# Node numbers for the duplicate-matching matrix: one bf16-coded int16 value in place of a high and a low bf16 part

A Trainium2 kernel in raw Bass, reviewed for correctness before it was run.

## The reference

~~~python
import numpy as np
import jax
import jax.numpy as jnp
def _softmax(x, axis=-1):
    return jax.nn.softmax(x, axis=axis)
def _gelu(x):
    return jax.nn.gelu(x, approximate=True)
def _silu(x):
    return jax.nn.silu(x)
def _sigmoid(x):
    return jax.nn.sigmoid(x)
def _layernorm(x, axis=-1, eps=1e-05):
    m = jnp.mean(x, axis=axis, keepdims=True)
    v = jnp.var(x, axis=axis, keepdims=True)
    return (x - m) / jnp.sqrt(v + eps)
def _scatter_add(tgt, idx, src, axis=0):
    return tgt.at[idx].add(src)
def _segment_sum(src, seg, n):
    return jax.ops.segment_sum(src, seg, n)
kernel_name = 'mk_gnn_resnorm_d1_gnn_r8_35aaa1'
def setup_inputs(seed: int=0):
    np.random.seed(seed)
    _w = jnp.asarray
    def _rec_inputs():
        import jax
        import jax.numpy as jnp
        _gk = jax.random.key(seed)
        x = -0.0005121 + 1.001 * jax.random.normal(jax.random.fold_in(_gk, 1), (6250, 64), jnp.float32)
        src = jax.random.randint(jax.random.fold_in(_gk, 2), (200000,), 0, 6250, jnp.int32)
        dst = jax.random.randint(jax.random.fold_in(_gk, 3), (200000,), 0, 6250, jnp.int32)
        _o = jnp.argsort(dst, stable=True)
        src = src[_o]
        dst = dst[_o]
        edge_attr_64 = -9.77346e-05 + 0.999888 * jax.random.normal(jax.random.fold_in(_gk, 12), (200000, 64), jnp.float32)
        return (x, src, dst, edge_attr_64)
    x, src, dst, edge_attr_64 = _rec_inputs()
    def _L0_gnn_setup():
        import jax, jax.numpy as jnp
        import numpy as np
        N_NODES = 6250
        N_EDGES = 100000
        D_EDGE = 64
        D_NODE = 64
        D_IN = 2 * D_EDGE + D_NODE
        D_HID = 256
        D_OUT = 64
        key = jax.random.key(seed)
        ks = jax.random.split(key, 6)
        node_feat = jax.random.normal(ks[0], (N_NODES, D_NODE), dtype=jnp.float32)
        edge_feat = jax.random.normal(ks[1], (N_EDGES, D_EDGE), dtype=jnp.float32)
        senders = jax.random.randint(ks[2], (N_EDGES,), 0, N_NODES, dtype=jnp.int32)
        receivers = jax.random.randint(ks[3], (N_EDGES,), 0, N_NODES, dtype=jnp.int32)
        W1 = jax.random.normal(ks[4], (D_IN, D_HID), dtype=jnp.float32) * (1.0 / np.sqrt(D_IN))
        b1 = jnp.zeros((D_HID,), dtype=jnp.float32)
        W2 = jax.random.normal(ks[5], (D_HID, D_OUT), dtype=jnp.float32) * (1.0 / np.sqrt(D_HID))
        b2 = jnp.zeros((D_OUT,), dtype=jnp.float32)
        return {'node_feat': node_feat, 'edge_feat': edge_feat, 'senders': senders, 'receivers': receivers, 'W1': W1, 'b1': b1, 'W2': W2, 'b2': b2}
    _L0_gnn_all = _L0_gnn_setup()
    _L0_gnn_in = {k: v for k, v in _L0_gnn_all.items() if k in ('W1', 'b1', 'W2', 'b2')}
    del _L0_gnn_all
    return {'x': x, 'src': src, 'dst': dst, 'edge_attr_64': edge_attr_64, 'L0_gnn_W1': _L0_gnn_in['W1'], 'L0_gnn_b1': _L0_gnn_in['b1'], 'L0_gnn_W2': _L0_gnn_in['W2'], 'L0_gnn_b2': _L0_gnn_in['b2']}
def reference(x, src, dst, edge_attr_64, L0_gnn_W1, L0_gnn_b1, L0_gnn_W2, L0_gnn_b2):
    import jax
    import jax.numpy as jnp
    def _L0_gnn_ref(node_feat, edge_feat, senders, receivers, W1, b1, W2, b2):
        import jax, jax.numpy as jnp
        import numpy as np
        N_NODES = 6250
        N_EDGES = 100000
        D_EDGE = 64
        D_NODE = 64
        D_IN = 2 * D_EDGE + D_NODE
        D_HID = 256
        D_OUT = 64
        in_agg = jax.ops.segment_sum(edge_feat, receivers, num_segments=N_NODES)
        out_agg = jax.ops.segment_sum(edge_feat, senders, num_segments=N_NODES)
        to_updater = jnp.concatenate([in_agg, out_agg, node_feat], axis=1)
        h = jax.nn.relu(to_updater @ W1 + b1)
        return h @ W2 + b2
    x = _layernorm(x + _L0_gnn_ref(x, edge_attr_64, src, dst, L0_gnn_W1, L0_gnn_b1, L0_gnn_W2, L0_gnn_b2), axis=-1)
    return x
_drawn_inputs = setup_inputs
def setup_inputs(seed=0):
    import zlib
    import numpy as np
    out = dict(_drawn_inputs(seed))
    spreads = {'L0_gnn_b1': (0.0, 0.355), 'L0_gnn_b2': (0.0, 0.281)}
    factors = {}
    for name, (base, spread) in spreads.items():
        noise = np.random.default_rng([zlib.crc32(name.encode()), seed]).standard_normal(out[name].shape)
        drawn = base * np.exp(spread * noise) if base else spread * noise
        out[name] = jnp.asarray(drawn.astype(out[name].dtype))
    for name, factor in factors.items():
        out[name] = (out[name] * factor).astype(out[name].dtype)
    return out
~~~

## The kernel before

This version passed the check below.

Parts that the change does not touch are left out, as marked.

~~~python
from contextlib import ExitStack
import concourse.bass as bass
from concourse import mybir
from concourse.alu_op_type import AluOpType as ALU
N_NODES = 6250
N_EDGES = 200000
D = 64
D_HID = 256
P = 128
EPS = 1e-05
COLS = 16
QUAD = 4
QUADS = COLS // QUAD
CHUNK = P * COLS
N_CHUNKS = -(-N_EDGES // CHUNK)
LAST_EDGES = N_EDGES - (N_CHUNKS - 1) * CHUNK
LAST_PARTS = LAST_EDGES // COLS
PAD = CHUNK - LAST_EDGES
PAIRS = N_CHUNKS // 2
assert N_CHUNKS % 2 == 0 and LAST_EDGES % COLS == 0 and PAD <= LAST_EDGES
OUT_TABLES = 4
TABLE_ROWS = 6400
SPARE = N_NODES
ZERO_TIMES = 5
assert TABLE_ROWS >= N_NODES + P and TABLE_ROWS % P == 0
NT = N_NODES // P
N_TILES = NT + 1
REST = N_NODES - NT * P
GT = 4
assert NT % (2 * GT) == 0
SHARE = 5
SHARE_FROM = COLS - SHARE
GROUP_BLOCKS = 7
GROUP_NODES = GROUP_BLOCKS * P
NODE_GROUPS = -(-N_NODES // GROUP_NODES)
UNITS = 4
SHARE_CHUNKS = N_CHUNKS - 2 - NODE_GROUPS * UNITS
SHARE_PAIRS = SHARE_CHUNKS // 2
UNIT_TILES = SHARE_CHUNKS // UNITS
SLOT_W = 3 * D + 2
OH_BUFS = 6
assert SHARE_CHUNKS % 2 == 0 and SHARE_CHUNKS % UNITS == 0
assert NODE_GROUPS * GROUP_NODES <= TABLE_ROWS
ALL_TABLES = OUT_TABLES + 1
POW = 60
def build(nc, x, src, dst, edges, w1, b1, w2, b2, consts, out):
    fp32 = mybir.dt.float32
    bf16 = mybir.dt.bfloat16
    i32 = mybir.dt.int32
    ACT = mybir.ActivationFunctionType
    AX = mybir.AxisListType
    fp16 = mybir.dt.float16
    out_tab = nc.dram_tensor("out_tables", (ALL_TABLES * TABLE_ROWS, D), fp32, kind="Internal").ap()
    slot_tab = nc.dram_tensor("slot_tiles", (NODE_GROUPS, P, SHARE_CHUNKS * SLOT_W), bf16, kind="Internal").ap()
    in_tab = nc.dram_tensor("in_table", (TABLE_ROWS, D), fp32, kind="Internal").ap()
    with ExitStack() as ctx:
        def sb(name, shape, dt=fp32):
            return ctx.enter_context(nc.sbuf_tensor(name, shape, dt))
        def ps(name, shape):
            return ctx.enter_context(nc.psum_tensor(name, shape, fp32))
        def sem(name):
            return ctx.enter_context(nc.semaphore(name))
# ... lines 63 to 75 left out
        ones_bf = sb("ones_bf", [P, P], bf16)
        slot = sb("slot", [P, SHARE_CHUNKS + 1, SHARE])
        share_nodes = sb("share_nodes", [P, SHARE_CHUNKS, SHARE, 2], bf16)
        fullest = sb("fullest", [P, 1])
        spare_row = sb("spare_row", [P, 1])
        ident_bf = sb("ident_bf", [P, P], bf16)
        ones = sb("ones", [P, P])
        zeros = sb("zeros", [P, 1, TABLE_ROWS // P // ZERO_TIMES * D])
        rows_i = [None, sb("rows_i1", [N_CHUNKS, CHUNK], i32)]
        part_i = sb("part_i", [N_CHUNKS, CHUNK], i32)
        rows_hi = [sb(f"rows_hi{n}", [N_CHUNKS, CHUNK], bf16) for n in range(2)]
        rows_lo = [sb(f"rows_lo{n}", [N_CHUNKS, CHUNK], bf16) for n in range(2)]
        cols_f = [sb(f"cols_f{n}", [P, N_CHUNKS, COLS]) for n in range(2)]
        lowest = sb("lowest", [N_CHUNKS, 1])
        highest = sb("highest", [N_CHUNKS, 1])
        wide = sb("wide", [N_CHUNKS, 1])
        diag = sb("diag", [N_CHUNKS, N_CHUNKS])
        base = sb("base", [P, N_CHUNKS])
        off_base = sb("off_base", [P, N_CHUNKS])
        win_at = sb("win_at", [1, 1 + N_CHUNKS], i32)
        shift = sb("shift", [P, 1])
        flag_i = sb("flag_i", [P, 1], i32)
        feat = [sb(f"feat{b}", [P, COLS, D]) for b in range(2)]
        rest = [sb(f"rest{b}", [P, COLS, D]) for b in range(2)]
        parts = [sb(f"parts{b}", [P, COLS, 1 + SLOT_W], bf16) for b in range(2)]
        iota_bf = sb("iota_bf", [P, P], bf16)
        same = [sb(f"same{b}", [P, QUAD, P], bf16) for b in range(2)]
# ... lines 103 to 110 left out
        with ExitStack() as early:
            def sb_early(name, shape, dt=fp32):
                return early.enter_context(nc.sbuf_tensor(name, shape, dt))
# ... lines 114 to 122 left out
        with ExitStack() as middle:
            def sb_middle(name, shape, dt=fp32):
                return middle.enter_context(nc.sbuf_tensor(name, shape, dt))
# ... lines 126 to 131 left out
        with ExitStack() as late:
            def sb_late(name, shape, dt=fp32):
                return late.enter_context(nc.sbuf_tensor(name, shape, dt))
# ... lines 135 to 156 left out
        s_xz = sem("s_xz")
        s_one = sem("s_one")
        s_zero = sem("s_zero")
        s_pad = sem("s_pad")
        s_pre = sem("s_pre")
        s_tp = sem("s_tp")
        s_te = sem("s_te")
        s_b = sem("s_b")
        s_f = [sem(f"s_f{n}") for n in range(2)]
        s_lo_rows = sem("s_lo_rows")
        s_hi_rows = sem("s_hi_rows")
        s_feat = [sem(f"s_feat{b}") for b in range(2)]
        s_hi = sem("s_hi")
        s_rest = sem("s_rest")
        s_mid = sem("s_mid")
        s_lo = sem("s_lo")
        s_nodes = sem("s_nodes")
        s_same = sem("s_same")
        s_hot = sem("s_hot")
        s_rel = sem("s_rel")
# ... lines 177 to 206 left out
        GROUPS = NT // GT
# ... lines 208 to 221 left out
        s_o = sem("s_o")
        s_y = sem("s_y")
        s_yb = sem("s_yb")
        s_st = sem("s_st")
        s_ag = sem("s_ag")
        s_mv = sem("s_mv")
        s_rs = sem("s_rs")
        s_ln = sem("s_ln")
        s_out = sem("s_out")
        PRE_FLAG = 24
        W_LOADS = 5
        block = ctx.enter_context(nc.Block())
        class Mode:
            def __init__(self, n, cols=COLS, window=False, share=False, sums=False, only=0):
                self.n, self.cols, self.window, self.share, self.sums, self.only = n, cols, window, share, sums, only
                self.quads = [(QUAD * q, min(QUAD, cols - QUAD * q)) for q in range(-(-cols // QUAD))]
        SHARING = Mode(0, SHARE_FROM, window=True, share=True)
        SUMMING = Mode(0, window=True, sums=True)
        PLAIN = Mode(0, window=True)
        BY_DST = Mode(1)
        SHARE_BY_SRC = Mode(0, only=SHARE_FROM)
        SHARE_QUADS = len(SHARING.quads)
# ... lines 244 to 248 left out
        def main_loop(e, pair, before_group=None, after_group=None):
# ... lines 250 to 252 left out
                if before_group:
                    before_group(g)
                with e.Fori(0, UNITS // 2) as k:
                    pair(g * (UNITS // 2) + k + SHARE_PAIRS, SUMMING, (g, k))
                if after_group:
                    after_group(g)
            pair(PAIRS - 1, PLAIN, None)
        row_view = [v[0:(N_CHUNKS - 1) * CHUNK].rearrange("(c k) -> c k", k=CHUNK) for v in (src, dst)]
        ROUNDS = -(-NODE_GROUPS // 2)
        PRE_RANKS = 19
        def unit_tiles(q):
            return range(UNIT_TILES * q // QUADS, UNIT_TILES * (q + 1) // QUADS)
        TB = 5
        TBATCH = [(n, a, min(a + TB, COLS)) for n in range(2) for a in range(0, COLS, TB)]
        BATCHES = len(TBATCH) // 2
        def tiles_of(t, g, lead=0):
            if isinstance(g, int) and g == GROUPS:
                return t[lead + NT * P:lead + (NT + 1) * P, :]
            return t[bass.ds(g * (GT * P) + lead, GT * P), :].rearrange("(p t) d -> p (t d)", t=GT)
        def tiles_in(g):
            return 1 if isinstance(g, int) and g == GROUPS else GT
        def tile_cols(t, g, n):
            return t[:, bass.ds(g * GT, n), :]
        def all_groups(e, group):
            with e.Fori(0, GROUPS // 2 - 1) as j:
# ... lines 278 to 282 left out
        def _(e):
            for n, v in enumerate((src, dst)):
                full = (N_CHUNKS - 1) // 16 * 16
                e.dma_start(rows_i[n][0:full, :], row_view[n][0:full, :]).then_inc(s_row[n], 16)
                e.dma_start(rows_i[n][full:N_CHUNKS - 1, :], row_view[n][full:, :]).then_inc(s_row[n], 16)
                last = v[(N_CHUNKS - 1) * CHUNK:N_EDGES].rearrange("(a k) -> a k", a=1)
                e.dma_start(rows_i[n][N_CHUNKS - 1:N_CHUNKS, 0:LAST_EDGES], last).then_inc(s_row[n], 16)
                e.dma_start(rows_i[n][N_CHUNKS - 1:N_CHUNKS, LAST_EDGES:CHUNK],
                            last[:, LAST_EDGES - PAD:LAST_EDGES]).then_inc(s_row[n], 16)
            def load_chunks(pair, first_chunk, last_pair):
                for b in range(2):
                    c = first_chunk + b
                    e.wait_ge(s_rest, c + 1)
                    if last_pair and b == 1:
                        e.wait_ge(s_pad, 1 if first_chunk == N_CHUNKS - 2 else 2)
                        e.dma_start(feat[b][0:LAST_PARTS, :, :],
                                    edges[(N_CHUNKS - 1) * CHUNK:N_EDGES, :].rearrange(
                                        "(p j) d -> p j d", j=COLS)).then_inc(s_feat[b], 16)
                    else:
                        at = (2 * pair + b) * CHUNK
                        e.dma_start(feat[b][:, :, :],
                                    edges[bass.ds(at, CHUNK), :].rearrange(
                                        "(p j) d -> p j d", j=COLS)).then_inc(s_feat[b], 16)
            def load_pair(i, mode, at):
                if mode is not SUMMING:
# ... lines 308 to 324 left out
            load_pair(PAIRS - 1, PLAIN, None)
            e.wait_ge(s_pre, PRE_FLAG)
            again = e.value_load(flag_i[0:1, 0:1], min_val=0, max_val=1)
            with e.If(again > 0):
# ... lines 329 to 333 left out
                with e.Fori(0, N_TILES) as i:
                    e.wait_ge(s_ina, i + 1)
                    e.dma_start(in_now[:, :], in_tab[bass.ds(i * P, P), :]).then_inc(s_inl, 16)
            def load_group(g, b):
                n = tiles_in(g)
# ... lines 339 to 357 left out
        def _(e):
# ... lines 359 to 370 left out
            def add_chunk(c, b, mode):
                e.wait_ge(s_tgt, c + 1)
                for t in range(mode.cols):
                    if t % QUAD == 0:
                        e.wait_ge(s_ev, quad_no(c, mode) + t // QUAD + 3)
                    at = bass.IndirectOffsetOnAxis(ap=target[b][:, t:t + 1], axis=0)
                    if mode.window:
# ... lines 378 to 385 left out
                        e.indirect_dma_start(out_tab, at, payload[b][:, t, :], None,
                                             element_offset=k * TABLE_ROWS * D, compute_op=ALU.add).then_inc(s_tab[k], 16)
                    else:
                        e.wait_ge(s_in, 16 * (COLS * (c - N_CHUNKS) + t + 1))
                        e.nop(nofuse=True)
                        e.indirect_dma_start(in_tab if mode is BY_DST else out_tab, at, payload[b][:, t, :], None,
                                             compute_op=ALU.add).then_inc(s_in, 16)
                    if t in (QUAD - 1, 2 * QUAD - 1):
                        e.sem_inc(s_free, 1)
# ... lines 395 to 398 left out
            for k in range(OUT_TABLES):
                e.wait_ge(s_tab[k], 16 * (uses(k, COLS) * (N_CHUNKS - SHARE_CHUNKS) + uses(k, SHARE_FROM) * SHARE_CHUNKS + 1))
            e.wait_ge(s_pre, PRE_FLAG)
            again = e.value_load(flag_i[0:1, 0:1], min_val=0, max_val=1)
            with e.If(again > 0):
# ... lines 404 to 406 left out
                with e.Fori(2 * PAIRS, 2 * PAIRS + SHARE_PAIRS) as i:
                    add_pair(i, SHARE_BY_SRC, None)
                e.wait_ge(s_in, 16 * (COLS * (N_CHUNKS + SHARE_CHUNKS) + 1))
                e.sem_inc(s_ina, 1)
            e.sem_inc(s_agg, 1)
            def group(j, g, b):
                e.wait_ge(s_ag, g + 1)
                e.nop(nofuse=True)
                e.tensor_tensor(rstd[:, 0:tiles_in(g)], var_eps[:, 0:tiles_in(g)], minus_half[:, 0:tiles_in(g)],
                                ALU.pow).then_inc(s_rs, 1)
            all_groups(e, group)
        @block.scalar
        def _(e):
            e.dma_start(cst[:, :], consts).then_inc(s_cst, 16)
            e.wait_ge(s_pre, 1)
            e.sem_inc(s_ev, 2)
            for n in range(2):
                e.wait_ge(s_row[n], 64)
                e.activation(rows_f[n][:, :], rows_i[n][:, :], ACT.Copy).then_inc(s_f[n], 1)
                if n == 0:
                    e.wait_ge(s_pre, 2)
                    e.activation(rows_hi[0][:, :], part_i[:, :], ACT.Copy).then_inc(s_hi_rows, 1)
            for w, (n, a, z) in enumerate(TBATCH):
                e.wait_ge(s_tp, w + 1)
                e.activation(cols_f[n][:, :, a:z].rearrange("p c j -> p j c"),
                             bank[w % 4][:, 0:(z - a) * N_CHUNKS].rearrange("p (j c) -> p j c", c=N_CHUNKS),
                             ACT.Copy).then_inc(s_te, 1)
            e.dma_start(w1io[:, :], w1[0:2 * D, :]).then_inc(s_w, 16)
            e.dma_start(w1x[:, :], w1[2 * D:3 * D, :]).then_inc(s_w, 16)
            e.dma_start(w2s[:, :, 0:D], w2.rearrange("(a p) n -> p a n", p=P)).then_inc(s_w, 16)
            with nc.allow_non_contiguous_dma(reason="256 biases, once"):
# ... lines 438 to 443 left out
            def split_hi(i, c, b):
                e.wait_ge(s_feat[b], 16 * (i + 1))
                e.wait_ge(s_quad, QUADS * c + 1)
                e.activation(parts[b][:, :, 1:1 + D], feat[b][:, :, :], ACT.Copy).then_inc(s_hi, 1)
            def split_mid(c, b):
                e.wait_ge(s_rest, c + 3)
                e.activation(parts[b][:, :, 1 + D:1 + 2 * D], rest[b][:, :, :], ACT.Copy).then_inc(s_mid, 1)
            def slots(i, c, b, mode, rounds):
                for r in rounds if mode.share else []:
# ... lines 453 to 456 left out
                    e.activation(slots_out[b][:, 2 * r:2 * r + n, :],
                                 ps_share[r % 2][:, 0:n * SLOT_W].rearrange("p (g w) -> p g w", w=SLOT_W),
                                 ACT.Copy).then_inc(s_slot_ev, 1)
            def chunk(i, c, b, mode, ahead):
                if ahead:
                    split_hi(i + b, c + 1, 1 - b)
                if mode.share:
                    e.activation(parts[b][:, SHARE_FROM:COLS, 1 + 3 * D:1 + SLOT_W],
                                 share_nodes[:, bass.ds(c, 1), :, :].rearrange("p a k w -> p (a k) w"),
                                 ACT.Copy).then_inc(s_nodes_in, 1)
                for q, (t, n) in enumerate(mode.quads):
                    if q < 2:
# ... lines 469 to 471 left out
                    e.activation(payload[b][:, t:t + n, :], quad[:, :, 1:D + 1], ACT.Copy)
                    e.activation(weights[b][:, t:t + n], quad[:, :, 0], ACT.Copy).then_inc(s_ev, 1)
                    if ahead and q == 0:
                        split_mid(c + 1, 1 - b)
# ... lines 476 to 484 left out
            def store_group(g):
                e.wait_ge(s_flush, g + 2)
                e.dma_start(out_tab[bass.ds(g * GROUP_NODES + OUT_TABLES * TABLE_ROWS, GROUP_NODES), :].rearrange(
                    "(a p) d -> p a d", p=P), group_sum[:, :, :]).then_inc(s_share_out, 16)
            def prologue(pair):
                split_hi(pair, 2 * pair, 0)
                split_mid(2 * pair, 0)
            prologue(0)
            main_loop(e, chunk_pair, after_group=store_group)
            e.wait_ge(s_pre, PRE_FLAG)
            again = e.value_load(flag_i[0:1, 0:1], min_val=0, max_val=1)
            with e.If(again > 0):
                e.wait_ge(s_lo_rows, 2)
                e.activation(rows_hi[1][:, :], part_i[:, :], ACT.Copy).then_inc(s_hi_rows, 1)
                prologue(PAIRS)
                with e.Fori(PAIRS, 2 * PAIRS - 1) as i:
                    chunk_pair(i, BY_DST, None)
                for b in range(2):
                    chunk(2 * PAIRS - 1, 4 * PAIRS - 2 + b, b, BY_DST, b == 0)
                prologue(2 * PAIRS)
                with e.Fori(2 * PAIRS, 2 * PAIRS + SHARE_PAIRS - 1) as i:
                    chunk_pair(i, SHARE_BY_SRC, None)
                for b in range(2):
                    chunk(2 * PAIRS + SHARE_PAIRS - 1, 2 * (2 * PAIRS + SHARE_PAIRS - 1) + b, b, SHARE_BY_SRC, b == 0)
            e.sem_inc(s_tail, 1)
            def out_of_transposes(g, b):
                n = tiles_in(g) * P
                e.wait_ge(s_nt, g + 1)
                e.activation(aggT[D:2 * D, bass.ds(g * (GT * P), n)], bank[b][D:2 * D, 0:n], ACT.Copy)
                e.activation(xT[b][:, 0:n], bank[b][0:D, 0:n], ACT.Copy).then_inc(s_cat, 1)
            def group(j, g, b):
                n = tiles_in(g) * P
# ... lines 517 to 527 left out
        def _(e):
            steps = [0]
            def step(ins):
                steps[0] += 1
                ins.then_inc(s_pre, 1)
                e.wait_ge(s_pre, steps[0])
            e.memset(zeros[:, :, :], 0.0).then_inc(s_zero, 1)
            e.memset(ones[:, :], 1.0).then_inc(s_one, 1)
            e.memset(xs[96:P, NT, :], 0.0).then_inc(s_xz, 1)
            e.memset(minus_half[:, :], -0.5)
            e.memset(w2s[:, :, D:2 * D], 0.0)
            e.memset(win_sum[1][:, :], 0.0)
            step(e.memset(win_at[:, :], 0))
            for s, first in ((s_wsum, 2), (s_wadd, 1), (s_rest, 2), (s_y, 2), (s_o, 1), (s_quad, QUADS + 1),
                             (s_tile, 2 * UNIT_TILES + 1), (s_slot_ev, 2), (s_flush, 1), (s_share_out, 16),
                             (s_slot_out[0], 16), (s_slot_out[1], 16)):
                e.sem_inc(s, first)
            e.wait_ge(s_row[0], 64)
            step(e.tensor_scalar(part_i[:, :], rows_i[0][:, :], 0x1F80, None, ALU.bitwise_and))
            e.tensor_tensor(rows_lo[0][:, :], rows_i[0][:, :], part_i[:, :], ALU.subtract).then_inc(s_lo_rows, 1)
            e.wait_ge(s_cst, 16)
            e.tensor_copy(ident_bf[:, :], ident).then_inc(s_one, 1)
            e.tensor_copy(iota_bf[:, :], iota)
            e.tensor_copy(iota_h[:, :], iota_group)
            e.tensor_copy(above_bf[:, :], above)
            e.memset(ones_bf[:, :], 1.0)
            e.memset(slot[:, SHARE_CHUNKS, :], -1.0)
            e.memset(nothing[:, :], 0.0)
            e.memset(before[:, :, 0, :], 0.0).then_inc(s_one, 1)
            for b in range(2):
                e.tensor_copy(parts[b][:, :, 0], weight.to_broadcast([P, COLS])).then_inc(s_one, 1)
            e.tensor_scalar(spare_row[:, :], part_no, float(SPARE), None, ALU.add).then_inc(s_one, 1)
            e.wait_ge(s_row[1], 64)
            step(e.tensor_reduce(lowest[:, :], rows_i[1][:, :], AX.X, ALU.min))
            step(e.tensor_reduce(highest[:, :], rows_i[1][:, :], AX.X, ALU.max))
            step(e.tensor_tensor(wide[:, :], highest[:, :], lowest[:, :], ALU.subtract))
            step(e.tensor_scalar(wide[:, :], wide[:, :], P - 0.5, None, ALU.is_gt))
            step(e.tensor_scalar(diag[:, :], ident[0:N_CHUNKS, 0:N_CHUNKS], lowest[:, 0:1], None, ALU.mult))
            e.wait_ge(s_b, 1)
            step(e.tensor_copy(base[:, :], bank[4][:, 0:N_CHUNKS]))
            step(e.tensor_copy(win_at[:, 1:], bank[4][0:1, 0:N_CHUNKS]))
            step(e.tensor_scalar(shift[:, :], bank[5][:, 0:1], 0.5, None, ALU.is_gt))
            e.wait_ge(s_te, BATCHES)
            e.wait_ge(s_one, 6)
            share = cols_f[0][:, 0:SHARE_CHUNKS, SHARE_FROM:COLS]
            whole = [P, SHARE_CHUNKS * SHARE]
            step(e.tensor_copy(node_i[:, :, :], share))
            step(e.tensor_scalar(node_hi_i[:, :, :], node_i[:, :, :], 0x1F80, None, ALU.bitwise_and))
            e.tensor_copy(share_nodes[:, :, :, 0], node_hi_i[:, :, :])
            e.tensor_tensor(share_nodes[:, :, :, 1], node_i[:, :, :], node_hi_i[:, :, :], ALU.subtract)
            for k in range(SHARE):
                last = e.tensor_tensor(
                    from_group[:, :, k, :],
                    cols_f[0][:, 0:SHARE_CHUNKS, SHARE_FROM + k:SHARE_FROM + k + 1].to_broadcast(
                        [P, SHARE_CHUNKS, NODE_GROUPS + 1]),
                    group_first.rearrange("p (a g) -> p a g", a=1).to_broadcast([P, SHARE_CHUNKS, NODE_GROUPS + 1]),
                    ALU.is_ge)
            step(last)
            step(e.tensor_tensor(in_group[:, :, :, :].rearrange("p c k g -> p (c k) g"),
                                 from_group[:, :, :, 0:NODE_GROUPS].rearrange("p c k g -> p (c k) g"),
# ... lines 588 to 612 left out
            def split_rest(c, b):
                e.wait_ge(s_hi, c + 1)
                e.tensor_tensor(rest[b][:, :, :], feat[b][:, :, :], parts[b][:, :, 1:1 + D],
                                ALU.subtract).then_inc(s_rest, 1)
            def split_lo(c, b):
                e.wait_ge(s_mid, c + 1)
                e.tensor_tensor(parts[b][:, :, 1 + 2 * D:1 + 3 * D], rest[b][:, :, :],
                                parts[b][:, :, 1 + D:1 + 2 * D], ALU.subtract).then_inc(s_lo, 1)
            def add_window(c, b, d):
                at = e.value_load(win_at[0:1, bass.ds(d, 1)], min_val=0, max_val=N_NODES)
                e.wait_ge(s_wT, c + 1)
                e.wait_ge(s_wadd, c + 2)
                e.tensor_tensor(aggT[0:D, bass.ds(at, P)], aggT[0:D, bass.ds(at, P)], ps_winT,
                                ALU.add).then_inc(s_wadd, 1)
            def to_slots(c, b, columns):
                for k in columns:
# ... lines 629 to 642 left out
            def chunk(c, b, d, mode, ahead, group, u):
                if mode.window:
                    e.wait_ge(s_quad, QUADS * c + 1)
                    e.tensor_scalar(rel[b][:, :], cols_f[1][:, bass.ds(d, 1), :].rearrange("p a j -> p (a j)"),
                                    off_base[:, bass.ds(d, 1)], None, ALU.subtract).then_inc(s_rel, 1)
                for q in range(QUADS):
                    e.wait_ge(s_quad, QUADS * c + q + 4)
                    if q < len(mode.quads):
                        t, n = mode.quads[q]
                        e.wait_ge(s_nodes, quad_no(c, mode) + q + 1)
                        own = cols_f[mode.n][:, bass.ds(d, 1), t:t + n].rearrange(
                            "p a (j k) -> p (a j) k", k=1).to_broadcast([P, n, P])
                        e.tensor_tensor(same[quad_buf(q, b, mode)][:, 0:n, :],
                                        ps_nodes[:, 0:n * P].rearrange("p (j k) -> p j k", k=P),
                                        own, ALU.is_equal).then_inc(s_same, 1)
                    if mode.window:
                        if q == 0:
                            e.wait_ge(s_rel, c + 1)
                        for j in range(QUAD):
                            hot = e.tensor_scalar(onehot[q % 2][:, j, :], iota_bf[:, :],
                                                  rel[b][:, QUAD * q + j:QUAD * q + j + 1], None, ALU.is_equal)
                        hot.then_inc(s_hot, 1)
                    if mode.share and q > 0:
                        to_slots(c + 1, 1 - b, range(2 * q - 2, min(2 * q, SHARE)))
                    if mode.sums:
                        if q == 0:
                            e.wait_ge(s_slot_in[b], group[1])
                            e.nop(nofuse=True)
                            e.scalar_tensor_tensor(slot_rel[b][:, :], slots_in[b][:, :, 3 * D],
                                                   group_first[:, bass.ds(group[0], 1)], slots_in[b][:, :, 3 * D + 1],
                                                   ALU.subtract, ALU.add).then_inc(s_slot_rel, 1)
                            e.wait_ge(s_slot_rel, u + 1)
                        tiles_to_nodes(u, b, unit_tiles(q))
# ... lines 676 to 693 left out
                if mode.window:
                    e.wait_ge(s_quad, QUADS * c + 9)
                    e.tensor_reduce(win_sum[b][:, :], ps_win[:, 0:3 * D].rearrange("p (k d) -> p d k", k=3),
                                    AX.X, ALU.add).then_inc(s_wsum, 1)
            def pad(c):
                e.wait_ge(s_rest, c + 1)
# ... lines 700 to 707 left out
            def flush(g):
                e.wait_ge(s_sums, g + 1)
                e.wait_ge(s_share_out, 16 * (g + 1))
                for k in range(4):
                    n = min(2, GROUP_BLOCKS - 2 * k)
                    last = e.tensor_reduce(group_sum[:, 2 * k:2 * k + n, :],
                                           ps_share[k][:, 0:n * 3 * D].rearrange("p (a k d) -> p a d k", k=3, d=D),
                                           AX.X, ALU.add)
                last.then_inc(s_flush, 1)
            def prologue(c):
                split_rest(c, 0)
                split_lo(c, 0)
            prologue(0)
            to_slots(0, 0, range(SHARE))
            main_loop(e, chunk_pair, after_group=flush)
            add_window(N_CHUNKS, 0, N_CHUNKS)
            again = e.value_load(flag_i[0:1, 0:1], min_val=0, max_val=1)
            with e.If(again > 0):
                e.wait_ge(s_hi_rows, 1)
                e.tensor_scalar(part_i[:, :], rows_i[1][:, :], 0x1F80, None, ALU.bitwise_and).then_inc(s_lo_rows, 1)
                e.wait_ge(s_lo_rows, 2)
                e.tensor_tensor(rows_lo[1][:, :], rows_i[1][:, :], part_i[:, :], ALU.subtract).then_inc(s_lo_rows, 1)
                prologue(2 * PAIRS)
                with e.Fori(PAIRS, 2 * PAIRS - 1) as i:
                    chunk_pair(i, BY_DST, None, N_CHUNKS)
                pad(4 * PAIRS - 1)
                for b in range(2):
                    chunk(4 * PAIRS - 2 + b, b, N_CHUNKS - 2 + b, BY_DST, b == 0, None, 0)
                prologue(4 * PAIRS)
                with e.Fori(2 * PAIRS, 2 * PAIRS + SHARE_PAIRS - 1) as i:
                    chunk_pair(i, SHARE_BY_SRC, None, 2 * N_CHUNKS)
# ... lines 739 to 742 left out
                with e.Fori(0, N_TILES) as i:
                    e.wait_ge(s_inT, i + 1)
                    cols = aggT[0:D, bass.ds(i * P, P)]
                    e.tensor_tensor(cols, cols, bank[0][0:D, 0:P], ALU.add).then_inc(s_ina, 1)
                e.wait_ge(s_ina, N_TILES + 1)
            e.wait_ge(s_wadd, N_CHUNKS + 3)
            e.sem_inc(s_in_ready, 1)
            e.sem_inc(s_tail, 1)
            def sum_tables(j, g, b):
# ... lines 752 to 754 left out
                e.tensor_reduce(x_out[b][:, 0:n, D:2 * D],
                                tabs[b][:, :, 0:n * D].rearrange("p k (r d) -> p r d k", d=D),
                                AX.X, ALU.add).then_inc(s_sum, 1)
            def group(j, g, b):
                n = tiles_in(g)
                e.wait_ge(s_o, g + 2)
                e.tensor_tensor(y_sum[:, 0:n, :], x_out[b][:, 0:n, 0:D],
                                bank[6 + b][:, 0:n * P].rearrange("p (t d) -> p t d", d=P)[:, :, 0:D],
                                ALU.add).then_inc(s_y, 1)
                e.wait_ge(s_y, g + 3)
                e.tensor_tensor(y[:, 0:n, :], y_sum[:, 0:n, :],
                                b2s[:, :].rearrange("p (a d) -> p a d", a=1).to_broadcast([P, n, D]),
                                ALU.add).then_inc(s_yb, 1)
                e.wait_ge(s_yb, g + 1)
                for t in range(n):
# ... lines 770 to 776 left out
                e.wait_ge(s_mv, g + 1)
                e.tensor_scalar(var_eps[:, 0:n], mv[:, 0:n, 1], EPS, None, ALU.add).then_inc(s_ag, 1)
                if not isinstance(g, int) or g + 2 <= GROUPS:
                    sum_tables(j + 1, g + 2, b)
# ... lines 781 to 791 left out
        def _(e):
# ... lines 793 to 803 left out
            e.wait_ge(s_one, 6)
            e.wait_ge(s_pre, 7)
            e.matmul(bank[4][:, 0:N_CHUNKS], ones[0:N_CHUNKS, :], diag[:, :], start=True, stop=True)
            e.matmul(bank[5][:, 0:1], ones[0:N_CHUNKS, :], wide[:, :], start=True, stop=True).then_inc(s_b, 1)
            e.wait_ge(s_pre, PRE_RANKS)
            counts = before[:, :, SHARE, :]
            e.matmul(bank[6][:, 0:SHARE_CHUNKS * NODE_GROUPS], above_bf[:, :], counts, start=True, stop=True)
            e.matmul(bank[7][:, 0:SHARE_CHUNKS * NODE_GROUPS], ones_bf[:, :], counts, start=True, stop=True).then_inc(s_ranks, 1)
            e.wait_ge(s_te, 2 * BATCHES)
            e.wait_ge(s_pre, PRE_FLAG)
            def window_to_columns(c, b):
                e.wait_ge(s_wsum, c + 2)
                e.wait_ge(s_wadd, c + 2)
                e.nop(nofuse=True)
                e.transpose(ps_winT, win_sum[1 - b][:, :], ident).then_inc(s_wT, 1)
            def spread(d, q, n):
                row = ident_bf[0:N_CHUNKS, bass.ds(d, 1)].to_broadcast([N_CHUNKS, P])
                for k, part in enumerate((rows_hi[n], rows_lo[n])):
                    v = part[:, :].rearrange("c (p q j) -> c q j p", q=QUADS, j=QUAD)
                    last = e.matmul(ps_nodes[:, :], row, v[:, q, :, :], start=(k == 0), stop=(k == 1))
                last.then_inc(s_nodes, 1)
            def slot_round(c, b, r):
                e.wait_ge(s_slot_ev, ROUNDS * c + r + 1)
                if r == 0:
                    e.wait_ge(s_to_slot, c + 1)
                    e.wait_ge(s_nodes_in, c + 1)
                for g in range(2 * r, min(2 * r + 2, NODE_GROUPS)):
                    o = g % 2 * SLOT_W
                    for k in range(SHARE):
                        last = e.matmul(ps_share[r % 2][:, o:o + SLOT_W], to_slot[b][:, k, g * P:(g + 1) * P],
# ... lines 834 to 851 left out
            def chunk(c, b, d, mode, u, more):
# ... lines 853 to 855 left out
                for q in range(QUADS):
# ... lines 857 to 877 left out
                    if mode.window:
                        e.wait_ge(s_hot, QUADS * c + q + 1)
                        for j in range(QUAD):
                            t = QUAD * q + j
                            last = e.matmul(ps_win[:, 0:3 * D], onehot[q % 2][:, j, :], parts[b][:, t, 1:1 + 3 * D],
                                            start=(t == 0), stop=(t == COLS - 1))
                        last.then_inc(s_quad, 1)
                        if mode.sums:
                            for i in unit_tiles(q):
                                sum_tile(u, b, i)
                    else:
                        e.drain().then_inc(s_quad, 1)
            def chunk_pair(i, mode, at, less=0):
                g, k = at or (0, 0)
                for b in range(2):
                    chunk(2 * i + b, b, 2 * i + b - less, mode, UNITS * g + 2 * k + b, mode is not PLAIN or b == 0)
            e.wait_ge(s_hi_rows, 1)
            e.wait_ge(s_lo_rows, 1)
            spread(0, 0, 0)
            main_loop(e, chunk_pair, before_group=zero_sums, after_group=end_sums)
            window_to_columns(N_CHUNKS, 0)
            again = e.value_load(flag_i[0:1, 0:1], min_val=0, max_val=1)
            with e.If(again > 0):
                e.wait_ge(s_hi_rows, 2)
                e.wait_ge(s_lo_rows, 3)
                with e.Fori(PAIRS, 2 * PAIRS) as i:
                    chunk_pair(i, BY_DST, None, N_CHUNKS)
                with e.Fori(2 * PAIRS, 2 * PAIRS + SHARE_PAIRS) as i:
                    chunk_pair(i, SHARE_BY_SRC, None, 2 * N_CHUNKS)
                with e.Fori(0, N_TILES) as i:
                    e.wait_ge(s_inl, 16 * i + 16)
                    e.wait_ge(s_ina, i + 1)
                    e.nop(nofuse=True)
                    e.transpose(bank[0][0:D, 0:P], in_now[:, :], ident).then_inc(s_inT, 1)
            e.sem_inc(s_tail, 1)
# ... lines 913 to 919 left out
            def group(j, g, b):
                n = tiles_in(g)
                e.wait_ge(s_cat, g + 1)
                for m in range(2):
                    h = bank[4 + m][:, 0:n * P]
                    e.matmul(h, w1io[:, m * P:(m + 1) * P], aggT[:, bass.ds(g * (GT * P), n * P)],
                             start=True, stop=False)
                    e.matmul(h, w1x[:, m * P:(m + 1) * P], xT[b][:, 0:n * P], start=False, stop=True).then_inc(s_h, 1)
                if not isinstance(g, int) or g < GROUPS:
                    transposes(g + 1, 1 - b)
# ... lines 930 to 941 left out
def kernel(x, src, dst, edge_attr_64, L0_gnn_W1, L0_gnn_b1, L0_gnn_W2, L0_gnn_b2):
# ... lines 943 to 946 left out
    consts = np.concatenate([np.eye(P, dtype=np.float32), np.tile(part.T, (P, 1)),
                             np.exp2(POW - part), np.exp2(part - POW), part, (part < part.T),
                             np.tile(np.arange(GROUP_NODES), (P, 1)),
                             np.tile(np.arange(NODE_GROUPS + 1) * GROUP_NODES, (P, 1)),
                             np.tile(np.arange(NODE_GROUPS) * P, (P, 1))], axis=1).astype(np.float32)
# ... lines 952 to 955 left out
    args = [nc.dram_tensor(k, v.shape, mybir.dt.from_np(v.dtype), kind="ExternalInput").ap()
            for k, v in arrays.items()]
    out = nc.dram_tensor("out", (N_NODES, D), mybir.dt.float32, kind="ExternalOutput").ap()
# ... lines 959 to 962 left out
~~~

## The change

The kernel broadcasts the node numbers of a chunk across partitions with a matmul and compares them with each partition's own number to find edges that share a node. A node number does not fit one bf16 value exactly, so it was split into two bf16 parts and summed by two matmuls. This version adds 0x3000 to the node number, stores it as int16 and reads those bits as bf16, so each node gets its own finite bf16 value. One matmul per quad then suffices, and the comparison takes the same code from `cols_code`. The split buffers, the ScalarE copy and two semaphores go away.

~~~diff
--- before.py
+++ after.py
@@ -41,13 +41,15 @@
 OH_BUFS = 6
 assert SHARE_CHUNKS % 2 == 0 and SHARE_CHUNKS % UNITS == 0
 assert NODE_GROUPS * GROUP_NODES <= TABLE_ROWS
 ALL_TABLES = OUT_TABLES + 1
+CODE = 0x3000
 POW = 60
 def build(nc, x, src, dst, edges, w1, b1, w2, b2, consts, out):
     fp32 = mybir.dt.float32
     bf16 = mybir.dt.bfloat16
     i32 = mybir.dt.int32
+    i16 = mybir.dt.int16
     ACT = mybir.ActivationFunctionType
     AX = mybir.AxisListType
     fp16 = mybir.dt.float16
     out_tab = nc.dram_tensor("out_tables", (ALL_TABLES * TABLE_ROWS, D), fp32, kind="Internal").ap()
@@ -81,11 +83,10 @@
         ident_bf = sb("ident_bf", [P, P], bf16)
         ones = sb("ones", [P, P])
         zeros = sb("zeros", [P, 1, TABLE_ROWS // P // ZERO_TIMES * D])
         rows_i = [None, sb("rows_i1", [N_CHUNKS, CHUNK], i32)]
-        part_i = sb("part_i", [N_CHUNKS, CHUNK], i32)
-        rows_hi = [sb(f"rows_hi{n}", [N_CHUNKS, CHUNK], bf16) for n in range(2)]
-        rows_lo = [sb(f"rows_lo{n}", [N_CHUNKS, CHUNK], bf16) for n in range(2)]
+        rows_code = [sb(f"rows_code{n}", [N_CHUNKS, CHUNK], i16) for n in range(2)]
+        cols_code = [sb(f"cols_code{n}", [P, N_CHUNKS, COLS], i16) for n in range(2)]
         cols_f = [sb(f"cols_f{n}", [P, N_CHUNKS, COLS]) for n in range(2)]
         lowest = sb("lowest", [N_CHUNKS, 1])
         highest = sb("highest", [N_CHUNKS, 1])
         wide = sb("wide", [N_CHUNKS, 1])
@@ -162,10 +163,9 @@
         s_tp = sem("s_tp")
         s_te = sem("s_te")
         s_b = sem("s_b")
         s_f = [sem(f"s_f{n}") for n in range(2)]
-        s_lo_rows = sem("s_lo_rows")
-        s_hi_rows = sem("s_hi_rows")
+        s_codes = sem("s_codes")
         s_feat = [sem(f"s_feat{b}") for b in range(2)]
         s_hi = sem("s_hi")
         s_rest = sem("s_rest")
         s_mid = sem("s_mid")
@@ -227,9 +227,9 @@
         s_mv = sem("s_mv")
         s_rs = sem("s_rs")
         s_ln = sem("s_ln")
         s_out = sem("s_out")
-        PRE_FLAG = 24
+        PRE_FLAG = 25
         W_LOADS = 5
         block = ctx.enter_context(nc.Block())
         class Mode:
             def __init__(self, n, cols=COLS, window=False, share=False, sums=False, only=0):
@@ -258,9 +258,9 @@
                     after_group(g)
             pair(PAIRS - 1, PLAIN, None)
         row_view = [v[0:(N_CHUNKS - 1) * CHUNK].rearrange("(c k) -> c k", k=CHUNK) for v in (src, dst)]
         ROUNDS = -(-NODE_GROUPS // 2)
-        PRE_RANKS = 19
+        PRE_RANKS = 20
         def unit_tiles(q):
             return range(UNIT_TILES * q // QUADS, UNIT_TILES * (q + 1) // QUADS)
         TB = 5
         TBATCH = [(n, a, min(a + TB, COLS)) for n in range(2) for a in range(0, COLS, TB)]
@@ -422,11 +422,8 @@
             e.sem_inc(s_ev, 2)
             for n in range(2):
                 e.wait_ge(s_row[n], 64)
                 e.activation(rows_f[n][:, :], rows_i[n][:, :], ACT.Copy).then_inc(s_f[n], 1)
-                if n == 0:
-                    e.wait_ge(s_pre, 2)
-                    e.activation(rows_hi[0][:, :], part_i[:, :], ACT.Copy).then_inc(s_hi_rows, 1)
             for w, (n, a, z) in enumerate(TBATCH):
                 e.wait_ge(s_tp, w + 1)
                 e.activation(cols_f[n][:, :, a:z].rearrange("p c j -> p j c"),
                              bank[w % 4][:, 0:(z - a) * N_CHUNKS].rearrange("p (j c) -> p j c", c=N_CHUNKS),
@@ -493,10 +490,8 @@
             main_loop(e, chunk_pair, after_group=store_group)
             e.wait_ge(s_pre, PRE_FLAG)
             again = e.value_load(flag_i[0:1, 0:1], min_val=0, max_val=1)
             with e.If(again > 0):
-                e.wait_ge(s_lo_rows, 2)
-                e.activation(rows_hi[1][:, :], part_i[:, :], ACT.Copy).then_inc(s_hi_rows, 1)
                 prologue(PAIRS)
                 with e.Fori(PAIRS, 2 * PAIRS - 1) as i:
                     chunk_pair(i, BY_DST, None)
                 for b in range(2):
@@ -542,10 +537,9 @@
                              (s_tile, 2 * UNIT_TILES + 1), (s_slot_ev, 2), (s_flush, 1), (s_share_out, 16),
                              (s_slot_out[0], 16), (s_slot_out[1], 16)):
                 e.sem_inc(s, first)
             e.wait_ge(s_row[0], 64)
-            step(e.tensor_scalar(part_i[:, :], rows_i[0][:, :], 0x1F80, None, ALU.bitwise_and))
-            e.tensor_tensor(rows_lo[0][:, :], rows_i[0][:, :], part_i[:, :], ALU.subtract).then_inc(s_lo_rows, 1)
+            step(e.tensor_scalar(rows_code[0][:, :], rows_i[0][:, :], CODE, None, ALU.add))
             e.wait_ge(s_cst, 16)
             e.tensor_copy(ident_bf[:, :], ident).then_inc(s_one, 1)
             e.tensor_copy(iota_bf[:, :], iota)
             e.tensor_copy(iota_h[:, :], iota_group)
@@ -568,8 +562,9 @@
             step(e.tensor_copy(win_at[:, 1:], bank[4][0:1, 0:N_CHUNKS]))
             step(e.tensor_scalar(shift[:, :], bank[5][:, 0:1], 0.5, None, ALU.is_gt))
             e.wait_ge(s_te, BATCHES)
             e.wait_ge(s_one, 6)
+            step(e.tensor_scalar(cols_code[0][:, :, :], cols_f[0][:, :, :], float(CODE), None, ALU.add))
             share = cols_f[0][:, 0:SHARE_CHUNKS, SHARE_FROM:COLS]
             whole = [P, SHARE_CHUNKS * SHARE]
             step(e.tensor_copy(node_i[:, :, :], share))
             step(e.tensor_scalar(node_hi_i[:, :, :], node_i[:, :, :], 0x1F80, None, ALU.bitwise_and))
@@ -649,9 +644,9 @@
                     e.wait_ge(s_quad, QUADS * c + q + 4)
                     if q < len(mode.quads):
                         t, n = mode.quads[q]
                         e.wait_ge(s_nodes, quad_no(c, mode) + q + 1)
-                        own = cols_f[mode.n][:, bass.ds(d, 1), t:t + n].rearrange(
+                        own = cols_code[mode.n][:, bass.ds(d, 1), t:t + n].bitcast(bf16).rearrange(
                             "p a (j k) -> p (a j) k", k=1).to_broadcast([P, n, P])
                         e.tensor_tensor(same[quad_buf(q, b, mode)][:, 0:n, :],
                                         ps_nodes[:, 0:n * P].rearrange("p (j k) -> p j k", k=P),
                                         own, ALU.is_equal).then_inc(s_same, 1)
@@ -722,12 +717,11 @@
             main_loop(e, chunk_pair, after_group=flush)
             add_window(N_CHUNKS, 0, N_CHUNKS)
             again = e.value_load(flag_i[0:1, 0:1], min_val=0, max_val=1)
             with e.If(again > 0):
-                e.wait_ge(s_hi_rows, 1)
-                e.tensor_scalar(part_i[:, :], rows_i[1][:, :], 0x1F80, None, ALU.bitwise_and).then_inc(s_lo_rows, 1)
-                e.wait_ge(s_lo_rows, 2)
-                e.tensor_tensor(rows_lo[1][:, :], rows_i[1][:, :], part_i[:, :], ALU.subtract).then_inc(s_lo_rows, 1)
+                e.tensor_scalar(rows_code[1][:, :], rows_i[1][:, :], CODE, None, ALU.add).then_inc(s_codes, 1)
+                e.tensor_scalar(cols_code[1][:, :, :], cols_f[1][:, :, :], float(CODE), None, ALU.add).then_inc(s_codes, 1)
+                e.wait_ge(s_codes, 2)
                 prologue(2 * PAIRS)
                 with e.Fori(PAIRS, 2 * PAIRS - 1) as i:
                     chunk_pair(i, BY_DST, None, N_CHUNKS)
                 pad(4 * PAIRS - 1)
@@ -817,12 +811,10 @@
                 e.nop(nofuse=True)
                 e.transpose(ps_winT, win_sum[1 - b][:, :], ident).then_inc(s_wT, 1)
             def spread(d, q, n):
                 row = ident_bf[0:N_CHUNKS, bass.ds(d, 1)].to_broadcast([N_CHUNKS, P])
-                for k, part in enumerate((rows_hi[n], rows_lo[n])):
-                    v = part[:, :].rearrange("c (p q j) -> c q j p", q=QUADS, j=QUAD)
-                    last = e.matmul(ps_nodes[:, :], row, v[:, q, :, :], start=(k == 0), stop=(k == 1))
-                last.then_inc(s_nodes, 1)
+                v = rows_code[n][:, :].bitcast(bf16).rearrange("c (p q j) -> c q j p", q=QUADS, j=QUAD)
+                e.matmul(ps_nodes[:, :], row, v[:, q, :, :], start=True, stop=True).then_inc(s_nodes, 1)
             def slot_round(c, b, r):
                 e.wait_ge(s_slot_ev, ROUNDS * c + r + 1)
                 if r == 0:
                     e.wait_ge(s_to_slot, c + 1)
@@ -890,17 +882,14 @@
             def chunk_pair(i, mode, at, less=0):
                 g, k = at or (0, 0)
                 for b in range(2):
                     chunk(2 * i + b, b, 2 * i + b - less, mode, UNITS * g + 2 * k + b, mode is not PLAIN or b == 0)
-            e.wait_ge(s_hi_rows, 1)
-            e.wait_ge(s_lo_rows, 1)
             spread(0, 0, 0)
             main_loop(e, chunk_pair, before_group=zero_sums, after_group=end_sums)
             window_to_columns(N_CHUNKS, 0)
             again = e.value_load(flag_i[0:1, 0:1], min_val=0, max_val=1)
             with e.If(again > 0):
-                e.wait_ge(s_hi_rows, 2)
-                e.wait_ge(s_lo_rows, 3)
+                e.wait_ge(s_codes, 2)
                 with e.Fori(PAIRS, 2 * PAIRS) as i:
                     chunk_pair(i, BY_DST, None, N_CHUNKS)
                 with e.Fori(2 * PAIRS, 2 * PAIRS + SHARE_PAIRS) as i:
                     chunk_pair(i, SHARE_BY_SRC, None, 2 * N_CHUNKS)
~~~

## The check

The check is the build for the chip, then a run in the instruction-level simulator with its race detector on. The run must end, and the outputs must be finite and agree with the reference within bounds. The ways it can end:

A. it passes
B. a data race: two accesses to the same memory (SBUF, PSUM or DRAM) that nothing orders, a PSUM bank conflict among them
C. a semaphore race: a wait that different increments can meet, or an increment or clear that is not ordered with a wait and can change what the wait sees
D. deadlock or hang: instructions wait on each other for ever, whether the build finds the cycle, the simulator stops, or the run times out
E. NaN or inf turns up in an output or on the way
F. wrong values: finite, but they differ from the reference by more than the check allows
G. a read of memory that was never written or still holds another tile's data, or an access out of bounds
H. the build refuses the kernel: no space, an operand or instruction that the hardware rules do not allow, or a check of the builder such as low-precision accumulation
I. the chip stops the program with an error

## The review, before the run

**The code itself.** Nodes run from 0 to 6249 (0x1869), so codes run from 0x3000 to 0x4869. Read as bf16 these are positive normals with exponent fields 0x60 to 0x90, about 2^-31 to 2^18. None is a NaN, an infinity or a subnormal, and different bit patterns give different values. int16 holds 18537 without saturating. Both additions stay far below 2^24, so fp32 arithmetic on VectorE is exact.

**The broadcast matmul.** `row` is one identity column, so each output is 1.0 times one code plus 97 products of 0 and a finite code. That is exact in fp32 PSUM. Every row of `rows_code` is written, because the sync engine fills all 98 rows of `rows_i`, the last one in two pieces. The view "c (p q j) -> c q j p" keeps its shape and strides, and the moving size is 4 × 128 = 512, one bank. A single `start=True, stop=True` replaces the pair. `s_nodes` still rises once per quad, so `quad_no(c, mode) + q + 1` keeps its meaning.

**The comparison.** `ps_nodes` holds the fp32 value of the bf16 code, and `own` is the same code converted from bf16, so `is_equal` is exact. There is only one PSUM input. `bitcast` keeps the element size, so the dynamic slice `bass.ds(d, 1)` needs no rescaling. The visible reader of `ps_nodes` is this line.

**Padding.** The last chunk's 704 padded entries repeat real node numbers, so they code like any other. A later edit of `cols_f[0]` would leave `cols_code[0]` stale, but none is shown.

**Counts on `s_pre`.** The first replacement keeps step 2. The new `cols_code[0]` step comes after `shift`, which is step 10, so it is step 11. Everything later moves by one: `PRE_RANKS` 19 to 20 and `PRE_FLAG` 24 to 25. TensorE's literal wait of 7 for `diag` precedes the insertion and stays right. A literal above 10 in an omitted line would be off by one, but the late points that are shown use the names.

**Ordering of `rows_code[0]`.** VectorE writes it at step 2. TensorE reads it first in `spread(0, 0, 0)`, after `e.wait_ge(s_pre, PRE_FLAG)`. Dropping the `s_hi_rows` and `s_lo_rows` waits is therefore safe.

**Ordering of `cols_code[0]`.** It reads all 16 columns of `cols_f[0]`. The preceding `e.wait_ge(s_te, BATCHES)` covers the four batches of n = 0. `step` then waits for the write before VectorE goes on.

**ScalarE's lost wait on step 2.** It guarded `part_i`, which is gone. `rows_f[n]` still waits on `s_row[n]`. The old `rows_lo[0]` read of `rows_i[0]` was not ordered by that wait either, so reuse of the early region did not depend on it.

**The `again` branch.** `rows_code[1]` and `cols_code[1]` each raise `s_codes` once. VectorE and TensorE both wait for 2 before use. `rows_i[1]` and `cols_f[1]` are persistent. With sorted dst and roughly 32 edges per node, a chunk spans about 65 nodes, so this branch should not run on the drawn input.

**Space.** Removed: 8192 + 4 × 4096 = 24576 bytes per partition. Added: 2 × 4096 + 2 × 3136 = 14464. The early, middle and late regions still start from a common base.

**Least trusted.** `e.tensor_scalar(rows_code[0][:, :], rows_i[0][:, :], CODE, None, ALU.add)` passes a Python int to an arithmetic op, while the column version passes `float(CODE)`. The Trainium skill's page "DVE: scalar operands, raw-bit mode, write accounting and state across instructions" says immediates are fp32 outside raw-bit mode. If the builder stored raw integer bits here, row and column codes would never match and sums would be wrong. An int for an int tensor is an ordinary form, and a builder should convert it for `add`.

A 89%, B 2%, C 1%, D 1%, E 1%, F 3%, G 0.5%, H 2%, I 0.5%.

Forecast: A.

## The result

The version passed the check.

## Why

The comparison needs equality only, and the code keeps equality. Nodes 0 to 6249 become 0x3000 to 0x4869. Read as bf16, the exponent field runs from 0x60 to 0x90, so every code is a positive normal number, and different nodes give different numbers.

**The broadcast.** `e.matmul(ps_nodes[:, :], row, v[:, q, :, :], start=True, stop=True)` selects one of 98 rows through an identity column. Each output is one code times 1.0 plus 97 products of zero with a finite code, so fp32 PSUM holds the code exactly. An offset above 0x6716 would have let node 6249 reach 0x7F80, an infinity in bf16. Zero times infinity would then put NaN into sums that only pass over that row. With no offset, nodes 1 to 127 would be subnormals, and whether they stay distinct is not shown.

**Both sides get the same code.** Rows come from integers, `tensor_scalar(rows_code[0][:, :], rows_i[0][:, :], CODE, ...)`. Columns come from floats, `tensor_scalar(cols_code[0][:, :, :], cols_f[0][:, :, :], float(CODE), ...)`. Had the plain int `CODE` been handled differently, an edge would not even match itself, and its payload would lose its own features. The pass closes this for src.

**Places that need the value keep the value.** `slot_rel` subtracts `group_first` from a node number that arrived in two parts. `share_nodes` therefore keeps its 0x1F80 split. Codes put there would have given wrong offsets, since bf16 codes do not add or subtract as node numbers do.

**Ordering.** `rows_code[0]` is step 2 on `s_pre`, and TensorE waits for `PRE_FLAG` before `spread(0, 0, 0)`, so the removed waits were no longer needed. `cols_code[0]` reads all 16 columns of `cols_f[0]`. `e.wait_ge(s_te, BATCHES)` stands before it, and the four batches of n = 0 cover columns 0 to 15.

**Counts.** The new step is number 11, after `shift`, which is 10. The literal 7 for `diag` lies before it and stays. `PRE_RANKS` goes to 20 and `PRE_FLAG` to 25. Left at 24, `PRE_FLAG` would have named the step before the one meant. `s_nodes` still rises once per quad, because the old pair carried its increment on the second matmul only.

**The second pass.** VectorE raises `s_codes` twice, and VectorE and TensorE each wait for 2.

**What is not settled.** The lines that set `flag_i` for the `again` branch are left out. `wide` marks a chunk whose dst range exceeds 127, and `fullest` may be a second ground. Sorted dst with 32 edges per node on average puts about 64 nodes in a chunk, so the first ground very likely did not arise; whether the branch ran is not shown. The dst codes and the `s_codes` ordering count as not run. Reuse of the early buffers lies in lines left out; the pass speaks for it on the path taken.

## On a chip

The skill page "VectorE: DVE Perf Modes" says integer operands are converted to fp32 and are exact below 2^24, which covers both additions, and the codes avoid subnormals, infinities and NaN. Nothing shown tests on a chip the bf16 reading of int16 bits in the matmul and in `is_equal`, nor the `again` branch. The saved time was not measured either.

## The review in hindsight

The forecast was right. The step that decided it was the range check: codes 0x3000 to 0x4869 are distinct finite normals, so an identity column carries them exactly through one matmul. The recount of `s_pre`, with the new write as step 11 and the literal 7 before it, closed the other likely slip.

The place trusted least, the int `CODE` beside `float(CODE)`, was well chosen: it is where the two sides of the comparison could have parted, and the pass settles it for src.

One argument was thinner than it needed to be. On reuse of the early region, the review reasoned from the old ScalarE wait only, though the old read in the `rows_lo[0]` line also raised `s_lo_rows`, which TensorE awaited. The firmer ground is that the new read of `rows_i[0]` is itself inside `step(...)`, so VectorE waits for it before any later step.

## What to carry to other kernels

When a number is replaced by a bit-pattern code, list every reader and separate those that test equality, where both sides must take the same code, from those that use the number itself by adding, subtracting or addressing; the latter need the plain number. Check the whole code range for infinities, NaN and subnormals, because a selecting matmul multiplies the unselected rows by zero, and zero times infinity is NaN; that subnormals stay distinct would have to be shown. When a step is inserted into a counted semaphore chain, recount every literal and named threshold on both sides of it. A branch that the test input does not enter needs its own check by reading.
